# A change to a kernel

A Trainium2 kernel in Tile for eight cores. Each change is traced through the code before it is run; then its result is given, and at the end why.

## The inputs

From the reference program:

~~~python
kernel_name = 'mk_decoder_postln_d1_seqx_r2_952c42'
~~~

The reference program's inputs, by name, type and shape, before any split over the cores:

~~~text
x: bfloat16 [16, 512, 512]
ctx_1024: bfloat16 [16, 512, 512]
L0_attn_Wqkv: bfloat16 [1536, 512]
L0_attn_Wout: bfloat16 [512, 512]
L0_attn_Wgate: bfloat16 [512, 512]
L0_attn_bgate: bfloat16 [512]
L0_attn_decay_param: bfloat16 [16]
L0_ffn_w_gate: bfloat16 [1536, 512]
L0_ffn_w_up: bfloat16 [1536, 512]
L0_ffn_w_down: bfloat16 [512, 1536]
~~~

## The kernel

This version passes the check below.

~~~python
import numpy as np
import ml_dtypes
import concourse.bass as bass
import concourse.tile as tile
from concourse import mybir
from concourse.libnrt import (
    TRN2_NUM_CORES_PER_NODE,
    PhysicalAddress,
    get_dma_mask_from_physical,
    logical_to_physical_core_id,
)
BF = mybir.dt.bfloat16
F32 = mybir.dt.float32
I16 = mybir.dt.int16
U16 = mybir.dt.uint16
ALU = mybir.AluOpType
ACT = mybir.ActivationFunctionType
AX = mybir.AxisListType
NODE = TRN2_NUM_CORES_PER_NODE
PIECES = tuple((i, 1) for i in range(8))
GROUPS = [list(range(8))]
QMAX = 32767.0
def input_shard_spec():
    ax = ("core_a", "core_b", "hbm")
    return {
        "x": (ax, None, None),
        "ctx_1024": (ax, None, None),
        "L0_ffn_w_gate": (ax, None),
        "L0_ffn_w_up": (ax, None),
        "L0_ffn_w_down": (None, ax),
    }
def _plan(node):
    phys = [logical_to_physical_core_id(lg, node, trn_type="TRN2") for lg in range(NODE)]
    return {phys[lg]: (lg % 8, phys[lg - lg % 8]) for lg in range(NODE)}
def _consts():
    ident = np.eye(128, dtype=np.float32)
    p = np.arange(128)
    bones = (p[:, None] // 32 == p[None, :] // 32).astype(np.float32)
    lt = np.zeros((128, 4, 128), np.float32)
    for d in range(4):
        e = p[None, :] + 128 * d - p[:, None]
        lt[:, d, :] = np.where(e >= 0, 0.9 ** np.maximum(e, 0), 0.0)
    return np.concatenate([ident, bones, lt.reshape(128, 512)], axis=1)
def kernel(tc, ins, outs):
    nc = tc.nc
    v, s, g, pe, sy = nc.vector, nc.scalar, nc.gpsimd, nc.tensor, nc.sync
    x, ctx = ins["x"], ins["ctx_1024"]
    wqkv, wout, wgate = ins["L0_attn_Wqkv"], ins["L0_attn_Wout"], ins["L0_attn_Wgate"]
    bgate, decp = ins["L0_attn_bgate"], ins["L0_attn_decay_param"]
    fg, fu, fd = ins["L0_ffn_w_gate"], ins["L0_ffn_w_up"], ins["L0_ffn_w_down"]
    out = outs[0]
    cdram = nc.inline_tensor(_consts().astype(ml_dtypes.bfloat16), name="cbf")
    idf = nc.inline_tensor(np.eye(128, dtype=np.float32), name="cf32")
    wd_dram = nc.dram_tensor("wd_bounce", [192, 512], BF)
    gath = nc.dram_tensor("gath", [1024, 4096], BF)
    from contextlib import ExitStack
    es = ExitStack()
    with es:
        cp = es.enter_context(tc.sbuf_pool(name="const", bufs=1))
        ps_ = tc.psum_pool(name="psum", bufs=1)
        ps = ps_.__enter__()
        def mm_ps(name="mm"):
            return ps.tile([128, 512], F32, name=name, tag="mm", bufs=5)
        def tr_ps(shape, dt=BF):
            return ps.tile(shape, dt, name="trp", tag="tr", bufs=2)
        wp_ = tc.sbuf_pool(name="wts", bufs=1, side="right")
        W = wp_.__enter__()
        cb = cp.tile([128, 768], BF, name="cb")
        idn = cp.tile([128, 128], F32, name="idn")
        ones4 = cp.tile([4, 128], F32, name="ones4")
        mhalf = cp.tile([128, 8], F32, name="mhalf")
        x_tok = cp.tile([128, 8, 512], BF, name="x_tok")
        x2 = cp.tile([128, 8, 512], BF, name="x2")
        xq = W.tile([128, 4, 1024], BF, name="xq")
        eg = W.tile([128, 8, 768], BF, name="eg")
        eu = W.tile([128, 8, 768], BF, name="eu")
        ed = cp.tile([128, 6144], BF, name="ed")
        mg = W.tile([128, 768], BF, name="mg")
        mu = W.tile([128, 768], BF, name="mu")
        ap_ = tc.sbuf_pool(name="attn", bufs=1)
        A = ap_.__enter__()
        wq_nat = A.tile([128, 12, 512], BF, name="wq_nat")
        wg_nat = A.tile([128, 4, 512], BF, name="wg_nat")
        wo_nat = A.tile([128, 4, 512], BF, name="wo_nat")
        gu = A.tile([96, 4, 512], BF, name="gu")
        dn = A.tile([128, 4, 192], BF, name="dn")
        bg4 = A.tile([4, 128], BF, name="bg4")
        dc4 = A.tile([4, 4], BF, name="dc4")
        ct = A.tile([128, 8, 512], BF, name="ct")
        xr = x[:, :, :].flatten().rearrange("(t p f) -> p t f", p=128, f=512)
        wqr = wqkv[:, :].rearrange("(m p) f -> p m f", p=128)
        s.dma_start(out=gu[:, 0:2, :], in_=fg[:, :].rearrange("(t p) f -> p t f", p=96))
        sy.dma_start(out=cb[:, 0:128], in_=cdram[:, 0:128])
        s.dma_start(out=dc4[:], in_=decp[:].rearrange("(m p) -> m p", p=4))
        sy.dma_start(out=x_tok[:, 0:4, :], in_=xr[:, 0:4, :])
        sy.dma_start(out=wq_nat[:, 4:8, :], in_=wqr[:, 4:8, :])
        sy.dma_start(out=wq_nat[:, 8:12, :], in_=wqr[:, 8:12, :])
        sy.dma_start(out=wq_nat[:, 0:4, :], in_=wqr[:, 0:4, :])
        sy.dma_start(out=bg4[:], in_=bgate[:].rearrange("(m p) -> m p", p=128))
        sy.dma_start(out=cb[:, 128:768], in_=cdram[:, 128:768])
        sy.dma_start(out=gu[:, 2:4, :], in_=fu[:, :].rearrange("(t p) f -> p t f", p=96))
        sy.dma_start(out=x_tok[:, 4:8, :], in_=xr[:, 4:8, :])
        sy.dma_start(out=wg_nat[:], in_=wgate[:, :].rearrange("(m p) f -> p m f", p=128))
        sy.dma_start(out=ct[:], in_=ctx[:, :, :].flatten().rearrange("(t p f) -> p t f", p=128, f=512))
        sy.dma_start(out=dn[:], in_=fd[:, :].rearrange("(t p) f -> p t f", p=128))
        sy.dma_start(out=wo_nat[:], in_=wout[:, :].rearrange("(m p) f -> p m f", p=128))
        sy.dma_start(out=idn[:], in_=idf[:, :])
        ident, bones, lt = cb[:, 0:128], cb[:, 128:256], cb[:, 256:768]
        s.preload_act_table_set("natural_log_exp_and_others")
        g.memset(ones4[:], 1.0)
        g.memset(mhalf[:], -0.5)
        LN6 = 13.815510557964274
        tiny = A.tile([128, 2], F32, name="tiny")
        g.memset(tiny[:, 0:1], 1e-30)
        g.memset(tiny[:, 1:2], LN6)
        onr = A.tile([1, 512], BF, name="onr")
        g.memset(onr[:], 1.0)
        c2t = ct
        for t in range(8):
            g.tensor_tensor(c2t[:, t, :], ct[:, t, :], ct[:, t, :], ALU.mult)
        xT = [A.tile([128, 4, 512], BF, name=f"xT{b}") for b in range(2)]
        wqT = A.tile([128, 12, 4, 128], BF, name="wqT")
        wgT = A.tile([128, 4, 4, 128], BF, name="wgT")
        woT = A.tile([128, 4, 4, 128], BF, name="woT")
        cols = A.tile([128, 4], F32, name="cols")
        dec = A.tile([128, 4], F32, name="dec")
        outT = [A.tile([128, 4, 512], BF, name=f"outT{b}") for b in range(2)]
        vT = [A.tile([128, 4, 512], BF, name=f"vT{b}") for b in range(2)]
        o2 = vT
        def cpy(eng, dst, src):
            if eng is s:
                s.copy(dst, src)
            else:
                v.tensor_copy(dst, src)
        def transpose_group(dst, srcs, eng):
            w = srcs[0].shape[0]
            pt = tr_ps([128, len(srcs) * w])
            for i, a in enumerate(srcs):
                pe.transpose(pt[:, i * w : (i + 1) * w], a, ident[0 : a.shape[0], 0 : a.shape[0]])
            cpy(eng, dst, pt[:])
        def do_xT(b, c2, eng):
            srcs = [x_tok[:, 4 * b + t, (2 * c2 + c) * 128 : (2 * c2 + c + 1) * 128] for c in range(2) for t in range(4)]
            transpose_group(xT[b][:, 2 * c2 : 2 * c2 + 2, :].rearrange("p a b -> p (a b)"), srcs, eng)
        def do_wT(dst, nat, m2, eng):
            srcs = [nat[:, m, c * 128 : (c + 1) * 128] for m in (2 * m2, 2 * m2 + 1) for c in range(4)]
            transpose_group(dst[:, 2 * m2 : 2 * m2 + 2].rearrange("p a b c -> p (a b c)"), srcs, eng)
        def do_wo(c2, eng):
            srcs = [wo_nat[:, o, (2 * c2 + c) * 128 : (2 * c2 + c + 1) * 128] for c in range(2) for o in range(4)]
            transpose_group(woT[:, 2 * c2 : 2 * c2 + 2].rearrange("p a b c -> p (a b c)"), srcs, eng)
        def do_cols():
            dcb = A.tile([4, 128], BF, name="dcb")
            g.tensor_copy(dcb[:].rearrange("p (a b) -> p a b", b=32), dc4[:].unsqueeze(2).to_broadcast([4, 4, 32]))
            pcol = tr_ps([128, 4])
            pe.transpose(pcol[:], dcb[:], ident[0:4, 0:4])
            s.activation(dec[:], pcol[:], ACT.Exp, scale=-1.0)
            v.tensor_scalar(dec[:], dec[:], 1.0, None, ALU.add)
            v.reciprocal(dec[:], dec[:])
            v.tensor_scalar(dec[:], dec[:], 1e-8, None, ALU.max)
        def do_bg():
            pcol = tr_ps([128, 4])
            pe.transpose(pcol[:], bg4[:], ident[0:4, 0:4])
            v.tensor_copy(cols[:], pcol[:])
        def quant(src, P, n, dst):
            nb = n // 32
            mx = A.tile([P, nb], F32, name=f"mx{P}", bufs=2)
            rc = A.tile([P, nb], F32, name=f"rc{P}", bufs=2)
            wi = A.tile([P, n], I16, name=f"wi{P}", bufs=2)
            b3 = src.rearrange("p (a b) -> p a b", b=32)
            v.tensor_reduce(mx[:], b3, AX.X, ALU.max, apply_absolute_value=True)
            v.tensor_scalar(mx[:], mx[:], 1.0 / 7.0, 1e-12, ALU.mult, ALU.max)
            v.reciprocal(rc[:], mx[:])
            w3 = wi[:].rearrange("p (a b) -> p a b", b=32)
            v.tensor_tensor(w3, b3, rc[:].unsqueeze(2).to_broadcast([P, nb, 32]), ALU.mult)
            v.tensor_tensor(dst.rearrange("p (a b) -> p a b", b=32), w3, mx[:].unsqueeze(2).to_broadcast([P, nb, 32]), ALU.mult)
        guq = A.tile([96, 4, 512], BF, name="guq")
        dnq = A.tile([128, 768], BF, name="dnq")
        wdT = A.tile([96, 2, 512], BF, name="wdT")
        def do_gu(wsel, mine):
            pt = tr_ps([128, 4, 192])
            for c in range(4):
                for t in range(2):
                    pe.transpose(pt[:, c, t * 96 : (t + 1) * 96], guq[:, 2 * wsel + t, c * 128 : (c + 1) * 128], ident[0:96, 0:96])
            v.tensor_copy(
                mine[:].rearrange("p (i c k) -> p c i k", c=4, k=12),
                pt[:].rearrange("p c (i k) -> p c i k", k=12),
            )
        def do_dn():
            pt = tr_ps([96, 2, 512])
            for t in range(2):
                for h in range(4):
                    pe.transpose(pt[:, t, h * 128 : (h + 1) * 128], dnq[:, h * 192 + t * 96 : h * 192 + (t + 1) * 96], ident)
            v.tensor_copy(wdT[:], pt[:])
            sy.dma_start(out=wd_dram[:, :].rearrange("(t p) f -> p t f", p=96), in_=wdT[:])
        def proj(b, m):
            p_ = mm_ps()
            for c in range(4):
                pe.matmul(p_[:], wqT[:, m, c, :], xT[b][:, c, :], start=(c == 0), stop=(c == 3))
            return p_
        def phi(p_, nm):
            e = A.tile([128, 512], BF, name="e", bufs=3)
            r = A.tile([128, 512], BF, name="r", bufs=3)
            o = A.tile([128, 512], BF, name=nm, bufs=3)
            s.activation(e[:], p_[:], ACT.Exp)
            s.activation(r[:], p_[:], ACT.Relu)
            v.tensor_scalar(e[:], e[:], 1.0, None, ALU.min)
            v.tensor_tensor(o[:], e[:], r[:], ALU.add)
            return o
        def att_a(b, j, mid_pe=None):
            kT = phi(proj(b, 4 + j), "kT")
            pv = proj(b, 8 + j)
            s.copy(vT[b][:, j, :], pv[:])
            if mid_pe:
                mid_pe()
            qT = phi(proj(b, j), "qT")
            kv = A.tile([128, 512], BF, name="kv", bufs=2)
            rkv = A.tile([128, 512], BF, name="rkv", bufs=2)
            rks = A.tile([128, 512], BF, name="rks", bufs=2)
            qk = A.tile([128, 512], BF, name="qk", bufs=2)
            qr = A.tile([128, 512], BF, name="qr", bufs=3)
            db = dec[:, j : j + 1].to_broadcast([128, 512])
            v.tensor_tensor_scan(rks[:], db, kT[:], 0.0, ALU.mult, ALU.add)
            v.tensor_tensor(qk[:], qT[:], rks[:], ALU.mult)
            v.tensor_tensor(kv[:], kT[:], vT[b][:, j, :], ALU.mult)
            v.tensor_tensor_scan(rkv[:], db, kv[:], 0.0, ALU.mult, ALU.add)
            v.tensor_tensor(qr[:], qT[:], rkv[:], ALU.mult)
            return qk, qr
        def att_b(b, j, qk, qr):
            pd = ps.tile([128, 512], F32, name="pd", tag="pd", bufs=1)
            pe.matmul(pd[:], bones, qk[:], start=True, stop=True)
            ld = A.tile([128, 512], F32, name="ld", bufs=2)
            rd = A.tile([128, 512], BF, name="rd", bufs=2)
            s.activation(ld[:], pd[:], ACT.Ln, bias=tiny[:, 0:1])
            s.activation(rd[:], ld[:], ACT.Exp, scale=-1.0)
            v.tensor_scalar(rd[:], rd[:], 1e6, None, ALU.min)
            v.tensor_tensor(outT[b][:, j, :], rd[:], qr[:], ALU.mult)
        def gate(b, m):
            pg = mm_ps()
            for c in range(4):
                pe.matmul(pg[:], wgT[:, m, c, :], outT[b][:, c, :], start=(c == 0), stop=(c == 3))
            gt = A.tile([128, 512], BF, name="gt", bufs=3)
            s.activation(gt[:], pg[:], ACT.Sigmoid, bias=cols[:, m : m + 1])
            d = A.tile([128, 512], BF, name="d", bufs=2)
            v.tensor_tensor(d[:], outT[b][:, m, :], vT[b][:, m, :], ALU.subtract)
            v.tensor_tensor(d[:], d[:], gt[:], ALU.mult)
            v.tensor_tensor(o2[b][:, m, :], d[:], vT[b][:, m, :], ALU.add)
        def q_gu(t):
            quant(gu[:, t, :], 96, 512, guq[:, t, :])
        r1 = wq_nat
        def do_r1(T):
            t = T % 4
            pr = mm_ps()
            for d_ in range(t + 1):
                pe.matmul(pr[:], lt[:, d_ * 128 : (d_ + 1) * 128], c2t[:, T - d_, :], start=(d_ == 0), stop=(d_ == t))
            s.activation(r1[:, T, :], pr[:], ACT.Identity, bias=1.0)
        with tc.manual_schedule(engines={mybir.EngineType.Activation, mybir.EngineType.PE}):
            do_xT(0, 0, v)
            do_xT(0, 1, s)
            do_cols()
            do_wT(wqT, wq_nat, 2, v)
            q_gu(0)
            do_wT(wqT, wq_nat, 4, s)
            q_gu(1)
            extra = {
                0: lambda: (do_wT(wqT, wq_nat, 3, v), do_wT(wqT, wq_nat, 5, s), do_wT(wqT, wq_nat, 1, v)),
                1: lambda: (do_xT(1, 0, s), do_xT(1, 1, v)),
                2: lambda: (do_bg(), do_wT(wgT, wg_nat, 0, s), do_r1(0), do_r1(1)),
                3: lambda: (do_wT(wgT, wg_nat, 1, s), do_r1(2), do_r1(3)),
                4: lambda: (do_wo(0, s), do_gu(0, mg), do_r1(4)),
                5: lambda: (do_wo(1, s), do_gu(1, mu), do_r1(5)),
                6: lambda: (do_dn(), do_r1(6), do_r1(7)),
            }
            pend = None
            for n in range(8):
                b, j = n // 4, n % 4
                if n == 0:
                    st_ = att_a(b, j, lambda: do_wT(wqT, wq_nat, 0, v))
                else:
                    st_ = att_a(b, j)
                if n in (1, 2):
                    q_gu(n + 1)
                if n == 4:
                    quant(dn[:].rearrange("p a b -> p (a b)"), 128, 768, dnq[:])
                if pend is not None:
                    att_b(*pend)
                if n in extra:
                    extra[n]()
                pend = (b, j) + st_
            gate_order = [(b, m) for b in range(2) for m in range(4)]
            att_b(*pend)
            s.preload_act_table_set("sigmoid_and_others")
            for b, m in gate_order:
                gate(b, m)
        with tc.collective(replica_groups=GROUPS, shared_outs=[eg[:], eu[:], ed[:]], sems=3) as cc:
            cc.remote_dma_broadcast_einops(eg[:], mg[:], remote_sem=cc.sems[0], repeat="R p f -> S p R f")
            cc.remote_dma_broadcast_einops(eu[:], mu[:], remote_sem=cc.sems[1], repeat="R p f -> S p R f")
            cc.remote_dma_broadcast_einops(
                ed[:], wd_dram[:, :].rearrange("(i k) f -> i (k f)", k=12), remote_sem=cc.sems[2], repeat="R i f -> S (R i) f"
            )
            cc.wait_inc(cc.sems[0], 16, acquire=[eg[:]])
            cc.wait_inc(cc.sems[1], 16, acquire=[eu[:]])
            cc.wait_inc(cc.sems[2], 16, acquire=[ed[:]])
        xm = cp.tile([128, 512], I16, name="xm")
        am2 = cp.tile([128, 2], F32, name="am2")
        RS = 512.0 ** -0.5
        for T in range(8):
            b, t = T // 4, T % 4
            py = mm_ps()
            for c in range(4):
                pe.matmul(py[:], o2[b][:, c, t * 128 : (t + 1) * 128], woT[:, c].rearrange("p a b -> p (a b)"), start=(c == 0), stop=False)
            pe.matmul(py[:], ident, x_tok[:, T, :], start=False, stop=True)
            def sm(nm, w=1):
                return A.tile([128, w], F32, name=nm, bufs=4)
            hs, hq, nm, nv, ee, rs, nb = [sm(n_) for n_ in ("hs", "hq", "nm", "nv", "ee", "rs", "nb")]
            junk = A.tile([128, 512], BF, name="junk", bufs=2)
            s.activation(junk[:], py[:], ACT.Copy, accum_out=hs[:])
            s.activation(junk[:], py[:], ACT.Square, scale=RS, accum_out=hq[:])
            v.tensor_scalar(nm[:], hs[:], -1.0 / 512.0, None, ALU.mult)
            v.scalar_tensor_tensor(nv[:], nm[:], nm[:], hq[:], ALU.mult, ALU.subtract)
            v.tensor_scalar(ee[:], nv[:], -1e-5, 1e-10, ALU.mult, ALU.add)
            y = A.tile([128, 512], F32, name="y", bufs=3)
            v.scalar_tensor_tensor(y[:], py[:], nm[:], r1[:, T, :], ALU.add, ALU.mult)
            st2, mv2 = sm("st2", 6), sm("mv2", 2)
            v.bn_stats(st2[:], y[:])
            v.bn_aggr(mv2[:], st2[:])
            v.tensor_tensor(ee[:], ee[:], mv2[:, 1:2], ALU.add)
            g.tensor_tensor(rs[:], ee[:], mhalf[:, 0:1], ALU.pow)
            v.scalar_tensor_tensor(nb[:], mv2[:, 0:1], -1.0, rs[:], ALU.mult, ALU.mult)
            s.activation(x2[:, T, :], y[:], ACT.Identity, bias=nb[:], scale=rs[:])
            if T == 7:
                v.tensor_reduce(am2[:, 0:1], xm[:].bitcast(BF), AX.X, ALU.max)
                v.tensor_reduce(am2[:, 1:2], x2[:, T, :], AX.X, ALU.max, apply_absolute_value=True)
            elif T == 0:
                v.tensor_scalar(xm[:], x2[:, T, :].bitcast(I16), 0x7FFF, None, ALU.bitwise_and)
            else:
                xa = A.tile([128, 512], I16, name="xa", bufs=2)
                v.tensor_scalar(xa[:], x2[:, T, :].bitcast(I16), 0x7FFF, None, ALU.bitwise_and)
                v.tensor_tensor(xm[:].bitcast(BF), xm[:].bitcast(BF), xa[:].bitcast(BF), ALU.max)
            if t % 2 == 1:
                pt = tr_ps([128, 4, 256])
                for c in range(4):
                    for t_ in range(2):
                        pe.transpose(pt[:, c, t_ * 128 : (t_ + 1) * 128], x2[:, T - 1 + t_, c * 128 : (c + 1) * 128], ident)
                cpy(v if T == 7 else s, xq[:, :, (T - 1) * 128 : (T + 1) * 128], pt[:])
        ap_.__exit__(None, None, None)
        ps_.__exit__(None, None, None)
        F = es.enter_context(tc.sbuf_pool(name="ffn", bufs=1))
        G = F.tile([128, 8, 12, 128], BF, name="G")
        U = F.tile([128, 8, 12, 128], BF, name="U")
        ps = es.enter_context(tc.psum_pool(name="psum2", bufs=1))
        def gmax(stat, n, nm, warm=None):
            dep, n1, n2 = warm or (None, 0, 0)
            with ExitStack() as ms:
                if warm:
                    ms.enter_context(tc.manual_schedule(engines={mybir.EngineType.PE}))
                    wps = ps.tile([128, 512], F32, name="wps", tag="mm2", bufs=3)
                pt = ps.tile([n, 128], F32, name="gm", tag="sm", bufs=2)
                pe.transpose(pt[:], stat, idn[:])
                for _ in range(n1):
                    pe.matmul(wps[:], ident, dep, start=True, stop=True)
                lm = cp.tile([n, 1], F32, name=f"lm{nm}")
                v.tensor_reduce(lm[:], pt[:], AX.X, ALU.max)
                al = cp.tile([n, 8], F32, name=f"al{nm}")
                with tc.collective(replica_groups=GROUPS, shared_outs=[al[:]], sems=1) as cc:
                    inc = cc.remote_dma_broadcast_einops(al[:], lm[:], remote_sem=cc.sems[0], repeat="R p f -> S p (R f)")
                    cc.wait_inc(cc.sems[0], inc, acquire=[al[:]])
                gm = cp.tile([n, 1], F32, name=f"gq{nm}")
                v.tensor_reduce(gm[:], al[:], AX.X, ALU.max)
                dg = cp.tile([n, n], F32, name=f"dg{nm}")
                v.tensor_scalar(dg[:], idn[0:n, 0:n], gm[:], None, ALU.mult)
                pb = ps.tile([128, n], F32, name="gb", tag="sm", bufs=2)
                pe.matmul(pb[:], ones4[0:n, :], dg[:], start=True, stop=True)
                for _ in range(n2):
                    pe.matmul(wps[:], ident, dep, start=True, stop=True)
            return pb
        wrm = cp.tile([128, 2], F32, name="wrm")
        def warm_act(func, dep):
            s.activation(wrm[:, 0:1], dep, func)
        def scl(nm):
            return cp.tile([128, 1], F32, name=nm)
        mx2 = gmax(am2[:], 2, "x", (x2[:, 7, :], 4, 5))
        warm_act(ACT.Silu, am2[:, 0:1])
        sx, rx, t0 = scl("sx"), scl("rx"), scl("t0")
        v.tensor_reduce(t0[:], mx2[:], AX.X, ALU.max)
        v.tensor_scalar(sx[:], t0[:], 1.0 / QMAX, 1e-12, ALU.mult, ALU.max)
        v.reciprocal(rx[:], sx[:])
        fp1_ = tc.sbuf_pool(name="ffn1", bufs=1)
        F1 = fp1_.__enter__()
        for b in range(2):
            for c2 in range(2):
                xi = F1.tile([128, 2, 512], I16, name="xi", tag="sp", bufs=2)
                sl = xq[:, 2 * c2 : 2 * c2 + 2, b * 512 : (b + 1) * 512]
                v.tensor_scalar(xi[:], sl, rx[:], None, ALU.mult)
                v.tensor_copy(sl, xi[:])
        def ffn_mm(w, k):
            p_ = ps.tile([128, 8, 128], F32, name="mm2", tag="mm2", bufs=3)
            for b in range(2):
                for c in range(4):
                    lhs = w[:].rearrange("p R f -> p (R f)")[:, c * 12 + k :: 48]
                    pe.matmul(p_[:, 4 * b : 4 * b + 4].rearrange("p a b -> p (a b)"), lhs, xq[:, c, b * 512 : (b + 1) * 512], start=(c == 0), stop=(c == 3))
            return p_
        R = F1.tile([128, 4, 8, 256], BF, name="R")
        s4 = cp.tile([128, 4], F32, name="s4")
        def rmax(dst, src, src2=None):
            v.tensor_tensor(dst, dst if src2 is None else src2, src, ALU.max)
        def fold(h, widths):
            for w in widths:
                for i in (2 * h, 2 * h + 1):
                    q = R[:, i].rearrange("p a b -> p (a b)")
                    v.tensor_tensor(q[:, 0:w], q[:, 0:w], q[:, w : 2 * w], ALU.max)
            if widths[-1] == 128:
                for i in (2 * h, 2 * h + 1):
                    q = R[:, i].rearrange("p a b -> p (a b)")
                    v.tensor_reduce(s4[:, i : i + 1], q[:, 0:128], AX.X, ALU.max)
        def pair(X, kp):
            return X[:, :, 2 * kp : 2 * kp + 2, :].rearrange("p t k f -> p t (k f)")
        def absmask(dst, src):
            v.tensor_scalar(dst.bitcast(I16), src.bitcast(I16), 0x7FFF, None, ALU.bitwise_and)
        Fs = {}
        def gate_part(kp):
            Ga = R[:, 0] if kp == 0 else F1.tile([128, 8, 256], BF, name="Ga", bufs=2)[:]
            Fa = F1.tile([128, 8, 256], BF, name="Fa", bufs=6)[:]
            for i in range(2):
                p_ = ffn_mm(eg, 2 * kp + i)
                s.copy(G[:, :, 2 * kp + i, :], p_[:])
                if kp == 0:
                    h_ = slice(i * 128, (i + 1) * 128)
                    absmask(Ga[:, :, h_], G[:, :, i, :])
                    s.activation(Fa[:, :, h_], G[:, :, i, :], ACT.Silu, scale=sx[:])
                    absmask(Fa[:, :, h_], Fa[:, :, h_])
            if kp:
                s.activation(Fa, pair(G, kp), ACT.Silu, scale=sx[:])
                absmask(Ga, pair(G, kp))
                rmax(R[:, 0], Ga)
                absmask(Fa, Fa)
            if kp == 1:
                rmax(R[:, 1], Fa, Fs[0])
            elif kp:
                rmax(R[:, 1], Fa)
            Fs[kp] = Fa
        def up_part(kp):
            Fa = Fs[kp]
            if kp < 5:
                Ua = R[:, 2] if kp == 0 else F1.tile([128, 8, 256], BF, name="Ua", tag="Ga", bufs=2)[:]
                for i in range(2):
                    p_ = ffn_mm(eu, 2 * kp + i)
                    s.copy(U[:, :, 2 * kp + i, :], p_[:])
                    if kp < 5:
                        s.activation(Ua[:, :, i * 128 : (i + 1) * 128], p_[:], ACT.Abs)
                if kp == 0:
                    v.tensor_tensor(R[:, 3], Fa, Ua, ALU.mult)
                else:
                    Pa = F1.tile([128, 8, 256], BF, name="Pa", tag="sp", bufs=2)
                    v.tensor_tensor(Pa[:], Fa, Ua, ALU.mult)
                    rmax(R[:, 2], Ua)
                    rmax(R[:, 3], Pa[:])
                if kp == 4:
                    fold(1, (1024,))
            else:
                for i in range(2):
                    p_ = ffn_mm(eu, 2 * kp + i)
                    s.copy(U[:, :, 2 * kp + i, :], p_[:])
                    Ua = F1.tile([128, 8, 128], BF, name="Ua1", tag="Ga", bufs=2)
                    absmask(Ua[:], U[:, :, 2 * kp + i, :])
                    Pa = F1.tile([128, 8, 128], BF, name="Pa1", tag="sp", bufs=2)
                    v.tensor_tensor(Pa[:], Fa[:, :, i * 128 : (i + 1) * 128], Ua[:], ALU.mult)
                    q = R[:, 2:4].rearrange("p i a b -> p i (a b)")
                    rmax(q[:, 0, 0:1024], Ua[:].rearrange("p a b -> p (a b)"))
                    rmax(q[:, 1, 0:1024], Pa[:].rearrange("p a b -> p (a b)"))
                fold(1, (512, 256, 128))
        def row(nm, n=2):
            return cp.tile([128, n], F32, name=nm)
        for kp in range(6):
            gate_part(kp)
        fold(0, (1024, 512, 256, 128))
        m2 = gmax(s4[:, 0:2], 2, "g")
        ta, sca, rca = row("ta"), row("sca"), row("rca")
        rg, kf = scl("rg"), scl("kf")
        v.tensor_scalar(ta[:], m2[:], 1.0 / QMAX, None, ALU.mult)
        v.tensor_scalar(ta[:, 0:1], ta[:, 0:1], sx[:], None, ALU.mult)
        v.tensor_scalar(sca[:], ta[:], 1e-12, None, ALU.max)
        v.reciprocal(rca[:], sca[:])
        sgc, sfc = sca[:, 0:1], sca[:, 1:2]
        v.tensor_scalar(rg[:], rca[:, 0:1], sx[:], None, ALU.mult)
        v.tensor_scalar(kf[:], rca[:, 1:2], sgc, 1.0 / 65536.0, ALU.mult, ALU.mult)
        def chain_a(T):
            v.tensor_scalar(G[:, T].bitcast(I16), G[:, T], rg[:], None, ALU.mult)
        Bs = {}
        def chain_b(T):
            S_ = F.tile([128, 12, 128], F32, name="S_", bufs=2)
            B_ = F.tile([128, 12, 128], U16, name="B_", bufs=6)
            s.activation(S_[:], G[:, T].bitcast(I16), ACT.Sigmoid, scale=sgc)
            s.activation(B_[:], S_[:], ACT.Copy, scale=65536.0)
            Bs[T] = B_
        def chain_c(T):
            gi = G[:, T].bitcast(I16)
            v.tensor_tensor(G[:, T], gi, Bs[T][:], ALU.mult)
            v.tensor_scalar(gi, G[:, T], kf[:], None, ALU.mult)
        for kp in range(4):
            up_part(kp)
        warm_act(ACT.Sigmoid, sca[:, 0:1])
        chain_a(0)
        up_part(4)
        chain_a(1)
        up_part(5)
        chain_b(0)
        chain_b(1)
        for T in range(2, 6):
            chain_a(T)
            chain_b(T)
        mb = gmax(s4[:, 2:4], 2, "u", (R[:, 2, 0:2, :].rearrange("p a b -> p (a b)"), 4, 10))
        tb, scb, rcb = row("tb"), row("scb"), row("rcb")
        ru, ko = scl("ru"), scl("ko")
        v.tensor_scalar(tb[:], mb[:], sx[:], 1.0 / QMAX, ALU.mult, ALU.mult)
        v.tensor_scalar(scb[:], tb[:], 1e-12, None, ALU.max)
        v.reciprocal(rcb[:], scb[:])
        rso = rcb[:, 1:2]
        v.tensor_scalar(ru[:], rcb[:, 0:1], sx[:], None, ALU.mult)
        v.tensor_scalar(ko[:], rso, sfc, scb[:, 0:1], ALU.mult, ALU.mult)
        dhi = cp.tile([128, 128], BF, name="dhi")
        dlo = cp.tile([128, 128], BF, name="dlo")
        rhi = cp.tile([128, 1], BF, name="rhi")
        rlo = cp.tile([128, 1], F32, name="rlo")
        ep3 = cp.tile([128, 1], F32, name="ep3")
        def diag():
            v.tensor_copy(rhi[:], rso)
            v.tensor_tensor(rlo[:], rso, rhi[:], ALU.subtract)
            v.tensor_scalar(dhi[:], ident, rso, None, ALU.mult)
            v.tensor_scalar(dlo[:], ident, rlo[:], None, ALU.mult)
            v.tensor_scalar(ep3[:], rso, rso, 1e-5, ALU.mult, ALU.mult)
        for T in range(4):
            chain_c(T)
        fp1_.__exit__(None, None, None)
        wp_.__exit__(None, None, None)
        recv_pool = es.enter_context(tc.sbuf_pool(name="recv", bufs=1, side="right"))
        recv = [recv_pool.tile([128, 7, n_, 512], BF, name=f"recv{i}") for i, (_, n_) in enumerate(PIECES)]
        O = x_tok
        gcc = es.enter_context(tc.collective(replica_groups=GROUPS, shared_outs=[r_[:] for r_ in recv], sems=len(PIECES) + 1))
        plans = [_plan(0), _plan(1)]
        of = out[:, :, :].flatten().rearrange("(r t p f) -> r p t f", r=8, p=128, f=512)
        def gather(i):
            t0, n = PIECES[i]
            sem = gcc.sems[i]
            for arm in tc.SwitchCoreId([mybir.EngineType.Pool, mybir.EngineType.SP], n=2 * NODE):
                plan = plans[arm.node_id_4 & 1]
                me = arm.pa.phys
                rank, root = plan[me]
                if rank:
                    pa = PhysicalAddress.from_phys(root)
                    gcc.remote_dma(
                        recv[i][:, rank - 1, :, :].rearrange("p a b -> p (a b)"),
                        O[:, t0 : t0 + n, :].rearrange("p a b -> p (a b)"),
                        remote_sem=sem,
                        pid=pa.pnc,
                        routing_id=pa.rid,
                        dma_engine_mask=get_dma_mask_from_physical(me, root),
                    )
                else:
                    inc = sum(
                        bin(get_dma_mask_from_physical(p_, root)).count("1")
                        for p_, (r_, root_) in plan.items()
                        if root_ == root and r_
                    )
                    sy.dma_start(out=of[0][:, t0 : t0 + n, :], in_=O[:, t0 : t0 + n, :])
                    gcc.wait_inc(sem, inc, acquire=[recv[i][:]])
                    for t in range(t0, t0 + n):
                        sy.dma_start(
                            out=of[1:8][:, :, t, :].rearrange("r p f -> p r f"),
                            in_=recv[i][:, :, t - t0, :],
                        )
        def down(T, ob):
            p_ = ps.tile([128, 512], F32, name="dn", tag="mm2", bufs=3)
            late = T == 0 or T >= 4
            if not late:
                pe.matmul(p_[:], dhi[:], x2[:, T, :], start=True, stop=False)
                pe.matmul(p_[:], dlo[:], x2[:, T, :], start=False, stop=False)
            for k in range(12):
                pe.matmul(p_[:], ob[:, k, :], ed[:, k * 512 : (k + 1) * 512], start=(late and k == 0), stop=(k == 11))
            if late:
                y = F.tile([128, 512], F32, name="y3", bufs=2)
                v.scalar_tensor_tensor(y[:], p_[:], scb[:, 1:2], x2[:, T, :], ALU.mult, ALU.add)
                p_ = y
            st = F.tile([128, 6], F32, name="st3", bufs=4)
            mv = F.tile([128, 2], F32, name="mv3", bufs=4)
            v.bn_stats(st[:], p_[:])
            v.bn_aggr(mv[:], st[:])
            ee = F.tile([128, 1], F32, name="ee3", bufs=4)
            if late:
                v.tensor_scalar(ee[:], mv[:, 1:2], 1e-5, None, ALU.add)
            else:
                v.tensor_tensor(ee[:], mv[:, 1:2], ep3[:], ALU.add)
            rs = F.tile([128, 1], F32, name="rs3", bufs=4)
            g.tensor_tensor(rs[:], ee[:], mhalf[:, 0:1], ALU.pow)
            nb = F.tile([128, 1], F32, name="nb3", bufs=4)
            v.scalar_tensor_tensor(nb[:], mv[:, 0:1], -1.0, rs[:], ALU.mult, ALU.mult)
            s.activation(O[:, T, :], p_[:], ACT.Identity, bias=nb[:], scale=rs[:])
            for i, (t0, n) in enumerate(PIECES):
                if t0 + n - 1 == T:
                    gather(i)
        def tail(T, ui_eng, oi_eng, ob_eng):
            C_ = U[:, T].bitcast(I16)
            if ui_eng is s:
                s.activation(C_, U[:, T], ACT.Copy, scale=ru[:])
            else:
                v.tensor_scalar(C_, U[:, T], ru[:], None, ALU.mult)
            v.tensor_tensor(U[:, T], G[:, T].bitcast(I16), C_, ALU.mult)
            if oi_eng is s:
                s.activation(C_, U[:, T], ACT.Copy, scale=ko[:])
            else:
                v.tensor_scalar(C_, U[:, T], ko[:], None, ALU.mult)
            cpy(ob_eng, U[:, T], C_)
        for T in range(8):
            tail(T, v if T in (0, 1, 2, 7) else s, v, v if T in (0, 7) else s)
            down(T, U[:, T])
            if T == 0:
                diag()
            if T in (1, 2):
                chain_a(T + 5)
                chain_b(T + 5)
            if T + 4 < 6:
                chain_c(T + 4)
            elif T in (2, 3):
                chain_c(T + 4)
        done = gcc.remote_sem_update_broadcast(gcc.sems[-1]).ins
        gcc.wait_inc(gcc.sems[-1], done.remote_sem_inc(), acquire=[r_[:] for r_ in recv], block_collective=True)
~~~

## The check

Each version is built for the chip and then run in the instruction-level simulator with its race detector on. The run must end, and the outputs must be finite and agree with the reference within bounds. A version can fail by a data race, a semaphore race, a deadlock, NaN or inf, wrong values, a read of memory that it has not written, or a refusal by the build. The simulator fills memory that was never written with NaN and refuses most reads of bytes that still belong to an earlier tile. Tile gives a tile its slot at its first write; tiles of one tag take their slots in the order in which the code first writes them, while other ready work may be reordered; a deadlock over slots is found when the kernel is built.

## Change 1, to the kernel above

~~~diff
--- before.py
+++ after.py
@@ -109,12 +109,8 @@
         s.preload_act_table_set("natural_log_exp_and_others")
         g.memset(ones4[:], 1.0)
         g.memset(mhalf[:], -0.5)
-        LN6 = 13.815510557964274
-        tiny = A.tile([128, 2], F32, name="tiny")
-        g.memset(tiny[:, 0:1], 1e-30)
-        g.memset(tiny[:, 1:2], LN6)
-        onr = A.tile([1, 512], BF, name="onr")
-        g.memset(onr[:], 1.0)
+        tiny = A.tile([128, 1], F32, name="tiny")
+        g.memset(tiny[:], 1e-30)
         c2t = ct
         for t in range(8):
             g.tensor_tensor(c2t[:, t, :], ct[:, t, :], ct[:, t, :], ALU.mult)
@@ -160,7 +156,7 @@
             pcol = tr_ps([128, 4])
             pe.transpose(pcol[:], bg4[:], ident[0:4, 0:4])
             v.tensor_copy(cols[:], pcol[:])
-        def quant(src, P, n, dst):
+        def quant(src, P, n, dst, eng=None):
             nb = n // 32
             mx = A.tile([P, nb], F32, name=f"mx{P}", bufs=2)
             rc = A.tile([P, nb], F32, name=f"rc{P}", bufs=2)
@@ -171,7 +167,7 @@
             v.reciprocal(rc[:], mx[:])
             w3 = wi[:].rearrange("p (a b) -> p a b", b=32)
             v.tensor_tensor(w3, b3, rc[:].unsqueeze(2).to_broadcast([P, nb, 32]), ALU.mult)
-            v.tensor_tensor(dst.rearrange("p (a b) -> p a b", b=32), w3, mx[:].unsqueeze(2).to_broadcast([P, nb, 32]), ALU.mult)
+            (eng or v).tensor_tensor(dst.rearrange("p (a b) -> p a b", b=32), w3, mx[:].unsqueeze(2).to_broadcast([P, nb, 32]), ALU.mult)
         guq = A.tile([96, 4, 512], BF, name="guq")
         dnq = A.tile([128, 768], BF, name="dnq")
         wdT = A.tile([96, 2, 512], BF, name="wdT")
@@ -229,22 +225,25 @@
             pe.matmul(pd[:], bones, qk[:], start=True, stop=True)
             ld = A.tile([128, 512], F32, name="ld", bufs=2)
             rd = A.tile([128, 512], BF, name="rd", bufs=2)
-            s.activation(ld[:], pd[:], ACT.Ln, bias=tiny[:, 0:1])
+            s.activation(ld[:], pd[:], ACT.Ln, bias=tiny[:])
             s.activation(rd[:], ld[:], ACT.Exp, scale=-1.0)
             v.tensor_scalar(rd[:], rd[:], 1e6, None, ALU.min)
             v.tensor_tensor(outT[b][:, j, :], rd[:], qr[:], ALU.mult)
-        def gate(b, m):
+        def gate_mm(b, m):
             pg = mm_ps()
             for c in range(4):
                 pe.matmul(pg[:], wgT[:, m, c, :], outT[b][:, c, :], start=(c == 0), stop=(c == 3))
+            return pg
+        def gate(b, m, pg=None):
+            pg = pg or gate_mm(b, m)
             gt = A.tile([128, 512], BF, name="gt", bufs=3)
             s.activation(gt[:], pg[:], ACT.Sigmoid, bias=cols[:, m : m + 1])
-            d = A.tile([128, 512], BF, name="d", bufs=2)
+            d = A.tile([128, 512], BF, name="d", bufs=5)
             v.tensor_tensor(d[:], outT[b][:, m, :], vT[b][:, m, :], ALU.subtract)
             v.tensor_tensor(d[:], d[:], gt[:], ALU.mult)
             v.tensor_tensor(o2[b][:, m, :], d[:], vT[b][:, m, :], ALU.add)
         def q_gu(t):
-            quant(gu[:, t, :], 96, 512, guq[:, t, :])
+            quant(gu[:, t, :], 96, 512, guq[:, t, :], g if t > 1 else v)
         r1 = wq_nat
         def do_r1(T):
             t = T % 4
@@ -279,17 +278,19 @@
                 if n in (1, 2):
                     q_gu(n + 1)
                 if n == 4:
-                    quant(dn[:].rearrange("p a b -> p (a b)"), 128, 768, dnq[:])
+                    quant(dn[:].rearrange("p a b -> p (a b)"), 128, 768, dnq[:], g)
                 if pend is not None:
                     att_b(*pend)
                 if n in extra:
                     extra[n]()
                 pend = (b, j) + st_
-            gate_order = [(b, m) for b in range(2) for m in range(4)]
+            pgs = [gate_mm(0, m) for m in range(4)]
             att_b(*pend)
             s.preload_act_table_set("sigmoid_and_others")
-            for b, m in gate_order:
-                gate(b, m)
+            for m in range(4):
+                gate(0, m, pgs[m])
+            for m in range(4):
+                gate(1, m)
         with tc.collective(replica_groups=GROUPS, shared_outs=[eg[:], eu[:], ed[:]], sems=3) as cc:
             cc.remote_dma_broadcast_einops(eg[:], mg[:], remote_sem=cc.sems[0], repeat="R p f -> S p R f")
             cc.remote_dma_broadcast_einops(eu[:], mu[:], remote_sem=cc.sems[1], repeat="R p f -> S p R f")
@@ -475,6 +476,8 @@
         m2 = gmax(s4[:, 0:2], 2, "g")
         ta, sca, rca = row("ta"), row("sca"), row("rca")
         rg, kf = scl("rg"), scl("kf")
+        sxq = scl("sxq")
+        v.tensor_scalar(sxq[:], sx[:], 1.0 / QMAX, None, ALU.mult)
         v.tensor_scalar(ta[:], m2[:], 1.0 / QMAX, None, ALU.mult)
         v.tensor_scalar(ta[:, 0:1], ta[:, 0:1], sx[:], None, ALU.mult)
         v.tensor_scalar(sca[:], ta[:], 1e-12, None, ALU.max)
@@ -508,10 +511,9 @@
             chain_a(T)
             chain_b(T)
         mb = gmax(s4[:, 2:4], 2, "u", (R[:, 2, 0:2, :].rearrange("p a b -> p (a b)"), 4, 10))
-        tb, scb, rcb = row("tb"), row("scb"), row("rcb")
+        scb, rcb = row("scb"), row("rcb")
         ru, ko = scl("ru"), scl("ko")
-        v.tensor_scalar(tb[:], mb[:], sx[:], 1.0 / QMAX, ALU.mult, ALU.mult)
-        v.tensor_scalar(scb[:], tb[:], 1e-12, None, ALU.max)
+        v.tensor_scalar(scb[:], mb[:], sxq[:], 1e-12, ALU.mult, ALU.max)
         v.reciprocal(rcb[:], scb[:])
         rso = rcb[:, 1:2]
         v.tensor_scalar(ru[:], rcb[:, 0:1], sx[:], None, ALU.mult)
@@ -569,7 +571,7 @@
                         )
         def down(T, ob):
             p_ = ps.tile([128, 512], F32, name="dn", tag="mm2", bufs=3)
-            late = T == 0 or T >= 4
+            late = T >= 4
             if not late:
                 pe.matmul(p_[:], dhi[:], x2[:, T, :], start=True, stop=False)
                 pe.matmul(p_[:], dlo[:], x2[:, T, :], start=False, stop=False)
@@ -610,15 +612,15 @@
             cpy(ob_eng, U[:, T], C_)
         for T in range(8):
             tail(T, v if T in (0, 1, 2, 7) else s, v, v if T in (0, 7) else s)
-            down(T, U[:, T])
             if T == 0:
                 diag()
+            down(T, U[:, T])
+            if T in (2, 3):
+                chain_a(T + 4)
+                chain_b(T + 4)
             if T in (1, 2):
-                chain_a(T + 5)
-                chain_b(T + 5)
-            if T + 4 < 6:
-                chain_c(T + 4)
-            elif T in (2, 3):
-                chain_c(T + 4)
+                chain_c(T + 3)
+            elif T in (3, 4):
+                chain_c(T + 3)
         done = gcc.remote_sem_update_broadcast(gcc.sems[-1]).ins
         gcc.wait_inc(gcc.sems[-1], done.remote_sem_inc(), acquire=[r_[:] for r_ in recv], block_collective=True)
~~~

### Trace

1. The diff in order.
 - `tiny` shrinks to [128,1], and `LN6` and `onr` go.
 - `quant` gains `eng`, which issues its last multiply.
 - `att_b` biases Ln by `tiny[:]`.
 - `gate` splits into `gate_mm` (PSUM tag `mm`) and `gate`. Tag `d` goes from 2 to 5 buffers.
 - `q_gu(2)`, `q_gu(3)` and the `dn` quant use `g`.
 - Four `gate_mm(0, m)` calls move ahead of the last `att_b`.
 - `sxq` is new, `tb` goes, and `scb` is formed in one instruction.
 - `late` drops T == 0, `diag()` moves ahead of `down(0)`, and the chain calls for tiles 4 to 7 shift.

2. Removed names. Is `tiny[:, 1:2]`, `LN6`, `onr` or `tb` still read? The only reader of `tiny` is the Ln in `att_b`, now `bias=tiny[:]`, a [128,1] fp32 column written by `g.memset(tiny[:], 1e-30)`. The printed code reads none of the others. The old `tb` was read only by the old `scb` line, which is replaced.

3. Space in SBUF is close, so bytes per partition are added with tiles rounded to 32.
 - `cp`: cb 1536, idn 512, ones4 512, mhalf 32, x_tok 8192, x2 8192, ed 12288, xm 1024, am2 32. Three `gmax` sets take 384. `wrm`, sx/rx/t0 and s4 take 160; ta/sca/rca/rg/kf 160; sxq 32; scb/rcb/ru/ko 128; dhi/dlo 512; rhi/rlo/ep3 96. Sum 33792.
 - `W`: 8192 + 12288 + 12288 + 1536 + 1536 = 35840.
 - `A`, natural inputs: 12288 + 4096 + 4096 + 4096 + 1536 + 256 + 32 + 8192 = 34592. tiny is 32. xT, wqT, wgT, woT, cols, dec, outT and vT: 8192 + 12288 + 8192 + 64 + 16384 = 45120. dcb is 256. Quant scratch: 256 + 2048 + 384 + 3072 = 5760. guq, dnq, wdT: 7680. e, r, kT, qT: 12288. kv, rkv, rks, qk: 8192. qr 3072, ld 4096, rd 2048, gt 3072, d 5 × 1024 = 5120. Nine small names at 4 × 32: 1152. junk, y, xa: 10240. Sum 142720.
 - Total: 33792 + 35840 + 142720 = 212352. The Trainium skill gives 224 KiB per partition less 16 KiB of descriptor scratch, so about 208 KiB. The margin is about 500 bytes. The version before stood at 210304, since `d` adds 3072 and `onr` gives back 1024. It fits, though any unseen builder reservation above that margin would break it.

4. Space in the FFN phase. No tile there changes except `tb` to `sxq`, both 32 bytes, so the sum is as before.

5. The multiply on `g`. Operands are `w3` (I16, SBUF), `mx` (F32 broadcast, SBUF) and `dst` (BF, SBUF). GpSimd cannot touch PSUM; none of these is in PSUM. The product is elementwise in each partition, so no core reads another core's partitions. The values are small integers times an fp32 scale computed in fp32, then rounded to bf16 as on Vector. The readers `do_gu(1, mu)` (n = 5) and `do_dn()` (n = 6) are traced after the writers at n = 1, 2 and 4, and Tile draws those edges. Can the Pool queue stall behind the eight squares of `ct`? Those wait only for a load issued at the start, so the wait ends.

6. PSUM banks for the early gates. Tags: `mm` 5, `tr` 2, `pd` 1, eight banks in all. At n = 7, `att_a(1,3)` takes three `mm` tiles, all drained by Activation instructions (`phi` and `s.copy`) that precede what follows. Then `pgs` takes four. The last `att_b` takes `pd`, whose earlier holder is released by the Ln of `att_b(1,2)`, earlier on Activation. So while four `pgs` are held nothing asks for more than the fifth bank until `gate(0, 0)`, and its sigmoid frees one.
 Activation order is Ln, Exp, sigmoids of batch 0, then each `gate(1, m)`. The matmuls of `gate(1,0)` take the fifth bank, `gate(1,1)` the bank freed by the first sigmoid. PE order is pgs, bones matmul, batch 1 gates. The bones matmul needs `qk`, from Vector, which waits on no sigmoid. No cycle is found.

7. Are the operands of the early matmuls written? `outT[0]` is completed by `att_b(0,3)`, issued at n = 4. `wgT` is filled in extras 2 and 3. Yes for all sixteen matmuls. `pg = pg or gate_mm(b, m)` receives a tile object; the printed lines show nothing that makes it false. If it were false, a second matmul group would be issued into another `mm` tile, which is a waste rather than a value change.

8. The in-place hazard of `o2 = vT`. `gate(0, m)` writes `vT[0][:, m, :]` and reads that same slice. The gate matmuls read `outT`, not `vT`, so moving them earlier crosses no write. Five `d` slots only loosen reuse.

9. `scb`. Before: max(mb · sx / QMAX, 1e-12). Now `sxq` = sx / QMAX, written after `gmax "g"` and before use, then mb · sxq and max. One PSUM tensor input, one fp32 [128,1] pointer scalar and one immediate are legal for Vector. The difference is an fp32 rounding. Column 0 still gives the scale for `ru`, column 1 for `rso`.

10. `down(0)` without `late`. It reads `dhi`, `dlo` and `ep3`; `diag()` now stands between `tail(0)` and `down(0)`, so all are written first. The accumulation starts with `dhi` (start=True), then `dlo`, then k = 0 with start=(late and k == 0), false, and stops at k = 11. The sum is x2 · rso + ob @ ed, i.e. the true row divided by scb[:,1]; the epsilon becomes 1e-5 · rso², as in tiles 1 to 3. Splitting rso into hi plus lo gives bf16 products accurate to roughly 16 bits. `p_` is one bank in a `mm2` slot.

11. The chain calls by hand.
 - Before the loop: `chain_c(0..3)`; a and b for 0 to 5.
 - T = 1: `chain_c(4)`. T = 2: a(6), b(6), then `chain_c(5)`.
 - T = 3: a(7), b(7), then `chain_c(6)`. T = 4: `chain_c(7)`.
 `tail(4)` follows T = 1, `tail(5)` follows T = 2, `tail(6)` follows T = 3, `tail(7)` follows T = 4. Each `G[:, T]` is therefore converted once and before its use.
 Does `B_` with 6 slots hold? Tiles 0 to 5 fill it; b(6) takes the slot read last by `chain_c(0)` and b(7) that of `chain_c(1)`, both issued before the loop. `S_` alternates over two.

12. Semaphores. No collective, `wait_inc` or remote DMA line changes. `gather(0)` still follows the write of `O[:, 0, :]`, and that tile's `x_tok` was last read in the attention phase.

13. Weighing. No fault is found. The riskiest new access is the early write of four `mm` banks, closed by the five-buffer tag and by the sigmoids that precede the batch 1 gates. The remaining doubts are the margin of about 500 bytes in SBUF and the mixed-dtype multiply on Pool. The forecast is a pass.

Verdict before the run: it passes the check (chance of passing: 84 in 100).

### Result

The version passed the check.

## Why change 1 passed

A near version read memory that it had not written, or went out of bounds:

~~~text
concourse.bass_interp.WorkerFailure: Worker process crashed during simulation: 1 (exit code 1), 2 (exit code 1), 3 (exit code 1), 4 (exit code 1), 5 (exit code 1), 6 (exit code 1), 7 (exit code 1), 8 (exit code 1)
Worker 1 raised RuntimeError: Attempt to read data for sbuf tensor dhi_1718 (id: 343) accessed memory that's uninitialized
(The other workers' errors are in this exception's `raised`, and on stderr.)
~~~

From that version to this one:

~~~diff
--- before.py
+++ after.py
@@ -110,10 +110,6 @@
         g.memset(ones4[:], 1.0)
         g.memset(mhalf[:], -0.5)
-        LN6 = 13.815510557964274
-        tiny = A.tile([128, 2], F32, name="tiny")
-        g.memset(tiny[:, 0:1], 1e-30)
-        g.memset(tiny[:, 1:2], LN6)
-        onr = A.tile([1, 512], BF, name="onr")
-        g.memset(onr[:], 1.0)
+        tiny = A.tile([128, 1], F32, name="tiny")
+        g.memset(tiny[:], 1e-30)
         c2t = ct
         for t in range(8):
@@ -230,5 +226,5 @@
             ld = A.tile([128, 512], F32, name="ld", bufs=2)
             rd = A.tile([128, 512], BF, name="rd", bufs=2)
-            s.activation(ld[:], pd[:], ACT.Ln, bias=tiny[:, 0:1])
+            s.activation(ld[:], pd[:], ACT.Ln, bias=tiny[:])
             s.activation(rd[:], ld[:], ACT.Exp, scale=-1.0)
             v.tensor_scalar(rd[:], rd[:], 1e6, None, ALU.min)
@@ -243,5 +239,5 @@
             gt = A.tile([128, 512], BF, name="gt", bufs=3)
             s.activation(gt[:], pg[:], ACT.Sigmoid, bias=cols[:, m : m + 1])
-            d = A.tile([128, 512], BF, name="d", bufs=2)
+            d = A.tile([128, 512], BF, name="d", bufs=5)
             v.tensor_tensor(d[:], outT[b][:, m, :], vT[b][:, m, :], ALU.subtract)
             v.tensor_tensor(d[:], d[:], gt[:], ALU.mult)
@@ -617,12 +613,12 @@
         for T in range(8):
             tail(T, v if T in (0, 1, 2, 7) else s, v, v if T in (0, 7) else s)
-            down(T, U[:, T])
             if T == 0:
                 diag()
+            down(T, U[:, T])
             if T in (2, 3):
                 chain_a(T + 4)
                 chain_b(T + 4)
-            if T in (0, 1):
-                chain_c(T + 4)
+            if T in (1, 2):
+                chain_c(T + 3)
             elif T in (3, 4):
                 chain_c(T + 3)
~~~

The place where the change could most easily break is `down(0)`. With `late = T >= 4`, tile 0 no longer takes the Vector residual add. It now reads `dhi` and `dlo` in the first two matmuls and `ep3` in the epsilon add.

All three are written only inside `diag()`, which the kernel before the change called after `down(T, U[:, T])` at T = 0. That order was harmless there, because `late = T == 0 or T >= 4` kept tile 0 off those tiles, and tile 1 came after `diag()`.

This version puts `if T == 0: diag()` between `tail` and `down`, so the writes are traced before the reads and Tile can order the two.

The near version shows what this order prevents. Its diff to this version leaves the `late` line alone but still calls `down` before `diag()`. Its run ended with "sbuf tensor dhi_1718 (id: 343) accessed memory that's uninitialized", and `dhi` is the stationary operand of the first matmul in `down(0)`. The rule comes from the check and that message: a matmul's read of never-written memory is refused. Tile derives dependencies from accesses already traced, so no later write can be ordered ahead of the read.

The other lines of that hunk only move `chain_c(4)` and `chain_c(5)` one trip later, still before `tail(4)` and `tail(5)`.

The trace in hindsight. The forecast was right. Step 10 decided it: it lists `dhi`, `dlo` and `ep3` as the new reads and closes them with `diag()` standing "between `tail(0)` and `down(0)`". Step 11 confirms that the shifted chain calls still precede their tails.

The byte sums recount to 33792 + 35840 + 142720 = 212352, which leaves about 500 bytes of the space of about 208 KiB.

Step 13 ranked the early `mm` banks as riskiest, while the near run points to `dhi`; the reasoning for both was already on the page. The result settles the two doubts left open for the build and simulator: the space fits, and the mixed-dtype multiply on Pool is accepted. Neither is shown on a chip (not run).

To carry over. When a condition is changed so that an earlier loop trip takes another path, list the tiles that path reads and check that the code which fills them is traced before those reads.
